# A change to a kernel

A Trainium2 kernel in Tile. Each change is traced through the code before it is run; then its result is given, and at the end why.

## The inputs

From the reference program:

~~~python
kernel_name = 'mk_adaln_d1_jaxref_r4_9b2dc8'
~~~

The reference program's inputs, by name, type and shape:

~~~text
L0_attn_x: float32 [4, 512, 512]
L0_attn_ln1_g: float32 [512]
L0_attn_ln1_b: float32 [512]
L0_attn_ln2_g: float32 [512]
L0_attn_ln2_b: float32 [512]
L0_attn_tm_decay: float32 [512]
L0_attn_tm_first: float32 [512]
L0_attn_tm_mk: float32 [1, 1, 512]
L0_attn_tm_mv: float32 [1, 1, 512]
L0_attn_tm_mr: float32 [1, 1, 512]
L0_attn_Wk: float32 [512, 512]
L0_attn_Wv: float32 [512, 512]
L0_attn_Wr: float32 [512, 512]
L0_attn_Wo: float32 [512, 512]
L0_attn_cm_mk: float32 [1, 1, 512]
L0_attn_cm_mr: float32 [1, 1, 512]
L0_attn_Wkey: float32 [2048, 512]
L0_attn_Wval: float32 [512, 2048]
L0_attn_Wcr: float32 [512, 512]
L0_ffn_Wsh_up: float32 [2, 512, 256]
L0_ffn_Wsh_down: float32 [2, 256, 512]
L0_ffn_Wrt_up: float32 [16, 512, 256]
L0_ffn_Wrt_down: float32 [16, 256, 512]
L0_ffn_W_router: float32 [512, 16]
L0_c: float32 [4, 512]
L0_wmod: float32 [512, 3072]
~~~

## The kernel

This version passes the check below.

~~~python
from contextlib import ExitStack
import concourse.bass as bass
import concourse.tile as tile
from concourse import mybir
from concourse.masks import make_identity
from concourse._compat import with_exitstack
F32 = mybir.dt.float32
I32 = mybir.dt.int32
AF = mybir.ActivationFunctionType
ALU = mybir.AluOpType
AX = mybir.AxisListType
P = 128
B, T, H = 4, 512, 512
NT = T // P
NK = H // P
FF = 4 * H
NF = FF // P
NG = FF // H
D = 256
ND = D // P
E_SH, E_RT = 2, 16
TOP = 2
N = B * T
NTT = B * NT
N_SLOT = (TOP * N - E_RT) // P + E_RT
ROWS = N_SLOT * P
EPS = 1e-5
N_ROW_TILES = 65
AHEAD = 3
NEG = -1e38
(LN1_G, LN1_B, LN2_G, LN2_B, FIRST, MK, MV, MR, CK, CR) = range(10)
(SA, CA, GA, SB, CB, GB) = range(6)
@with_exitstack
def adaln_block(
    ctx: ExitStack,
    tc: tile.TileContext,
    x: bass.AP,
    c_t: bass.AP,
    w_mod: bass.AP,
    vecs: bass.AP,
    wk_t: bass.AP,
    wv_t: bass.AP,
    wr_t: bass.AP,
    wo_t: bass.AP,
    wkey_t: bass.AP,
    wval_t: bass.AP,
    wcr_t: bass.AP,
    sh_up: bass.AP,
    sh_down: bass.AP,
    rt_up: bass.AP,
    rt_down: bass.AP,
    w_router: bass.AP,
    out: bass.AP,
):
    tc_guard = tc.manual_schedule(engines={getattr(mybir.EngineType, e) for e in ("PE", "DVE", "Activation", "Pool", "SP")})
    ctx.enter_context(tc_guard)
    nc = tc.nc
    SMALL = dict(allow_small_or_imprecise_dtypes=True)
    const = ctx.enter_context(tc.tile_pool(name="const", bufs=1))
    wpool = ctx.enter_context(tc.tile_pool(name="w", bufs=8))
    tpool = ctx.enter_context(tc.tile_pool(name="t", bufs=N_ROW_TILES))
    stat = ctx.enter_context(tc.tile_pool(name="stat", bufs=8))
    dram = ctx.enter_context(tc.tile_pool(name="dram", bufs=1, space=bass.MemoryType.DRAM))
    psum = ctx.enter_context(tc.tile_pool(name="psum", bufs=4, space=bass.MemoryType.PSUM))
    def bank(name, tag="ps"):
        return psum.tile([P, 512], F32, tag=tag, name=name)
    def row_tile(name, shape=(P, H)):
        return tpool.tile(list(shape), F32, tag="t", name=name)
    def w_tile(name):
        return wpool.tile([P, NK, H], F32, tag="w", name=name)
    def load_w(src, name, parts=1):
        w = w_tile(name)
        n = NK // parts
        rows = src.rearrange("(k p) o -> p k o", p=P)
        for i in range(parts):
            nc.sync.dma_start(w[:, i * n : (i + 1) * n, :], rows[:, i * n : (i + 1) * n, :])
        return w
    def load_mod(i, parts=1):
        return load_w(w_mod[:, i * H : (i + 1) * H], f"wmod_{i}", parts)
    def load_x(b, t, name):
        xt = row_tile(name)
        nc.sync.dma_start(xt, x[b, t * P : (t + 1) * P, :])
        return xt
    cs = const.tile([P, NK, B], F32, tag="cs", name="cs")
    nc.sync.dma_start(cs, c_t)
    vec = const.tile([P, 10, NK], F32, tag="vec", name="vec")
    nc.sync.dma_start(vec, vecs)
    x1s = [None] * B
    x1s[0] = [load_x(0, t, f"x_0_{t}") for t in range(NT)]
    wm = {CA: load_mod(CA, parts=4), SA: load_mod(SA, parts=4)}
    wk, wv = load_w(wk_t, "wk"), load_w(wv_t, "wv")
    x1s[1] = [load_x(1, t, f"x_1_{t}") for t in range(NT)]
    wr, wo = load_w(wr_t, "wr"), load_w(wo_t, "wo")
    ident = const.tile([P, P], F32, tag="ident", name="ident")
    make_identity(nc, ident)
    minus_half = const.tile([P, 1], F32, tag="mhalf", name="minus_half")
    nc.gpsimd.memset(minus_half, -0.5)
    neg = const.tile([P, 1], F32, tag="neg", name="neg")
    nc.gpsimd.memset(neg, NEG)
    ones = const.tile([P, H], F32, tag="ones", name="ones")
    nc.gpsimd.memset(ones, 1.0)
    csig = const.tile([P, NK, B], F32, tag="csig", name="csig")
    nc.scalar.activation(csig, cs, AF.Sigmoid)
    nc.vector.tensor_mul(cs, cs, csig)
    mod_d = dram.tile([6, B, H], F32, tag="mod", name="mod_d")
    def mod_products(rows):
        ps = bank(f"ps_mod_{rows[0]}", "acc")
        for k in range(NK):
            for j, i in enumerate(rows):
                nc.tensor.matmul(
                    ps[32 * j : 32 * j + B, :],
                    cs[:, k, :],
                    wm[i][:, k, :],
                    start=(k == 0),
                    stop=(k == NK - 1),
                    tile_position=(0, 32 * j),
                )
        return ps
    def mod_rows(rows, ps):
        row = row_tile(f"row_{rows[0]}")
        for j, i in enumerate(rows):
            at = slice(32 * j, 32 * j + B)
            if i in (CA, CB):
                nc.scalar.activation(row[at, :], ps[at, :], AF.Identity, bias=ones[at, 0:1])
            elif i in (SA, SB):
                nc.scalar.activation(row[at, :], ps[at, :], AF.Copy)
            else:
                mag = row_tile(f"mag_{i}")
                nc.scalar.activation(mag[at, :], ps[at, :], AF.Abs)
                nc.gpsimd.tensor_scalar(mag[at, :], mag[at, :], 0.25, None, ALU.max)
                nc.vector.tensor_scalar(row[at, :], ps[at, :], 0.0, 2.0, ALU.is_ge, ALU.mult)
                nc.vector.scalar_tensor_tensor(row[at, :], row[at, :], -1.0, mag[at, :], ALU.add, ALU.mult)
            nc.sync.dma_start(mod_d[i], row[at, :])
    def spread(i, b):
        t = row_tile(f"mod_{i}_{b}")
        nc.sync.dma_start(t, mod_d[i, b : b + 1, :].broadcast_to([P, H]))
        return t
    def spread_first(i):
        ps = bank(f"ps_first_{i}", "ps")
        if i == CA:
            nc.tensor.matmul(ps, ones[0:1, :P], ones[0:1, :], start=True, stop=False)
        for k in range(NK):
            nc.tensor.matmul(
                ps, cs[:, k, 0:1].broadcast_to([P, P]), wm[i][:, k, :], start=(k == 0 and i != CA), stop=(k == NK - 1)
            )
        return ps
    def statistics(src, name):
        st = stat.tile([P, 6], F32, tag="st", name=f"st_{name}")
        nc.vector.bn_stats(st, src)
        mv = stat.tile([P, 2], F32, tag="mv", name=f"mv_{name}")
        nc.vector.bn_aggr(mv, st)
        rstd = stat.tile([P, 1], F32, tag="rstd", name=f"rstd_{name}")
        nc.vector.tensor_scalar(rstd, mv[:, 1:2], EPS, None, ALU.add)
        nc.gpsimd.tensor_tensor(rstd, rstd, minus_half, ALU.pow)
        return mv, rstd
    def modulated(dst, src, s, gain, bias):
        mv, rstd = s
        nc.vector.scalar_tensor_tensor(dst, src, mv[:, 0:1], gain, ALU.subtract, ALU.mult)
        nc.vector.scalar_tensor_tensor(dst, dst, rstd, bias, ALU.mult, ALU.add)
    def shift_of(s, name):
        mv, rstd = s
        nm = stat.tile([P, 1], F32, tag="nm", name=f"nm_{name}")
        nc.vector.scalar_tensor_tensor(nm, mv[:, 0:1], -1.0, rstd, ALU.mult, ALU.mult)
        return nm
    def normed(src, s, name):
        mv, rstd = s
        nm = shift_of(s, name)
        n = row_tile(f"xn_{name}")
        nc.scalar.activation(n, src, AF.Identity, scale=rstd, bias=nm)
        return n
    def turned(xn, k, name, tag):
        ps = bank(f"ps_t_{name}_{k}", tag)
        for t in range(NT):
            nc.tensor.transpose(ps[:, t * P : (t + 1) * P], xn[t][:, k * P : (k + 1) * P], ident)
        return ps
    def affine(ps, k, gain, bias, name):
        hT = row_tile(f"hT_{name}_{k}", (P, T))
        nc.scalar.activation(hT, ps, AF.Identity, scale=vec[:, gain, k : k + 1], bias=vec[:, bias, k : k + 1])
        return hT
    def mixed(hT, k, m, name):
        t = row_tile(f"mix_{name}_{m}_{k}", (P, T))
        nc.scalar.activation(t, hT, AF.Copy, scale=vec[:, m, k : k + 1])
        if m == MR:
            u = row_tile(f"shift_{name}_{m}_{k}", (P, T))
            nc.scalar.activation(u, hT, AF.Copy, scale=inv[:, m - MK, k : k + 1])
            nc.gpsimd.tensor_add(t[:, 1:], t[:, 1:], u[:, : T - 1])
        else:
            nc.vector.scalar_tensor_tensor(
                t[:, 1:], hT[:, : T - 1], inv[:, m - MK, k : k + 1], t[:, 1:], ALU.mult, ALU.add
            )
        return t
    time_mixes, channel_mixes = [None] * B, [None] * B
    spreads = {}
    def time_loads(b):
        if x1s[b] is None:
            x1s[b] = [load_x(b, t, f"x_{b}_{t}") for t in range(NT)]
        spreads[b] = spread(CA, b), spread(SA, b)
    def mix_steps(xn, gain, bias, mixes, out, name, tag):
        ps = turned(xn, 0, name, tag)
        yield
        for k in range(NK):
            hT = affine(ps, k, gain, bias, name)
            for m in mixes:
                out[m].append(mixed(hT, k, m, name))
            if k + 1 < NK:
                ps = turned(xn, k + 1, name, tag)
            yield
    def time_front(b):
        xt = x1s[b]
        ca, sa = spreads.pop(b)
        s0, s1, xn = {}, {}, {}
        def a(t):
            s0[t] = statistics(xt[t], f"ln0_{b}_{t}")
        def m(t):
            modulated(xt[t], xt[t], s0[t], ca, sa)
            s1[t] = statistics(xt[t], f"ln1_{b}_{t}")
        def n(t):
            xn[t] = normed(xt[t], s1[t], f"ln1_{b}_{t}")
        a(0), a(1)
        yield
        m(0)
        yield
        m(1), n(0)
        yield
        a(2), a(3), n(1)
        yield
        m(2)
        yield
        m(3), n(2)
        yield
        n(3)
        yield
        yield
        time_mixes[b] = {i: [] for i in (MK, MV, MR)}
        yield from mix_steps(xn, LN1_G, LN1_B, (MK, MV, MR), time_mixes[b], f"ln1_{b}", "acc")
    def channel_front(b, tag):
        xt = x1s[b]
        s, xn = {}, {}
        for t in range(NT):
            s[t] = statistics(xt[t], f"ln2_{b}_{t}")
            if t >= 1:
                xn[t - 1] = normed(xt[t - 1], s[t - 1], f"ln2_{b}_{t - 1}")
            yield
        xn[NT - 1] = normed(xt[NT - 1], s[NT - 1], f"ln2_{b}_{NT - 1}")
        yield
        yield
        channel_mixes[b] = {i: [] for i in (CK, CR)}
        yield from mix_steps(xn, LN2_G, LN2_B, (CK, CR), channel_mixes[b], f"ln2_{b}", tag)
    def project(w, acts, m, ps):
        for k in range(NK):
            nc.tensor.matmul(ps, w[:, k, m * P : (m + 1) * P], acts[k], start=(k == 0), stop=(k == NK - 1))
    def project_tokens(w, acts, t, ps):
        for k in range(NK):
            nc.tensor.matmul(ps, acts[k][:, t * P : (t + 1) * P], w[:, k, :], start=(k == 0), stop=(k == NK - 1))
    rws = [None] * B
    pend = []
    def flush():
        while pend:
            pend.pop(0)()
    def exponents(b, m, ps_k):
        first = vec[:, FIRST, m : m + 1]
        p, e1, e2 = (row_tile(f"{n}_{b}_{m}", (P, T)) for n in ("p", "e1", "e2"))
        nc.vector.tensor_scalar(p, ps_k, first, NEG, ALU.add, ALU.max)
        nc.vector.scalar_tensor_tensor(e2, ps_k, first, p, ALU.add, ALU.subtract)
        nc.scalar.activation(e2, e2, AF.Exp)
        nc.scalar.activation(e1, p, AF.Exp, scale=-1.0, bias=neg)
        nc.scalar.activation(e1, e1, AF.Copy, scale=0.0)
        return p, e1, e2
    def fraction(b, m, ps_v, p, e1, e2):
        av = row_tile(f"av_{b}_{m}", (P, T))
        nc.gpsimd.tensor_add(p, e1, e2)
        nc.vector.tensor_mul(av, e2, ps_v)
        nc.gpsimd.tensor_add(av, av, e1)
        return p, av
    def gated(b, m, ps_r, p, e2):
        er = row_tile(f"er_{b}_{m}", (P, T))
        nc.scalar.activation(er, ps_r, AF.Exp, scale=-1.0)
        def divide():
            nc.vector.scalar_tensor_tensor(p, er, 1.0, p, ALU.add, ALU.mult)
            nc.vector.reciprocal(p, p)
            nc.gpsimd.tensor_mul(e2, e2, p)
        pend.append(divide)
        rws[b].append(e2)
    def k_step(b, m):
        ps = bank(f"ps_k_{b}_{m}")
        project(wk, time_mixes[b][MK], m, ps)
        yield
        out = exponents(b, m, ps)
        flush()
        return out
    def v_step(b, m, st, tag="ps"):
        ps = bank(f"ps_v_{b}_{m}", tag)
        project(wv, time_mixes[b][MV], m, ps)
        yield
        out = fraction(b, m, ps, *st)
        flush()
        return out
    def r_step(b, m, st):
        ps = bank(f"ps_r_{b}_{m}")
        project(wr, time_mixes[b][MR], m, ps)
        yield
        gated(b, m, ps, *st)
    def o_steps(b):
        flush()
        for t in range(NT):
            ps = bank(f"ps_o_{b}_{t}", "acc")
            project_tokens(wo, rws[b], t, ps)
            yield
            nc.vector.tensor_add(x1s[b][t], x1s[b][t], ps)
        rws[b] = None
    def time_first():
        b = 0
        rws[b] = []
        xt = x1s[b]
        s0 = [statistics(xt[t], f"ln0_{b}_{t}") for t in range(NT)]
        ca = spread_first(CA)
        for t in range(NT):
            nc.vector.scalar_tensor_tensor(xt[t], xt[t], s0[t][0][:, 0:1], ca, ALU.subtract, ALU.mult)
        sa = spread_first(SA)
        s1, xn = {}, {}
        for t in range(NT):
            nc.vector.scalar_tensor_tensor(xt[t], xt[t], s0[t][1], sa, ALU.mult, ALU.add)
            s1[t] = statistics(xt[t], f"ln1_{b}_{t}")
            if t >= 1:
                xn[t - 1] = normed(xt[t - 1], s1[t - 1], f"ln1_{b}_{t - 1}")
        xn[NT - 1] = normed(xt[NT - 1], s1[NT - 1], f"ln1_{b}_{NT - 1}")
        mod_rows((CA, SA), mod_products((CA, SA)))
        time_loads(1)
        wm[GA], wm[CB] = load_mod(GA), load_mod(CB)
        turns = [turned(xn, k, f"ln1_{b}", "acc") for k in range(NK)]
        hTs = []
        mx = time_mixes[b] = {i: [] for i in (MK, MV, MR)}
        kps = [bank(f"ps_k_{b}_{m}") for m in range(NK)]
        for k in range(NK):
            hTs.append(affine(turns[k], k, LN1_G, LN1_B, f"ln1_{b}"))
            mx[MK].append(mixed(hTs[k], k, MK, f"ln1_{b}"))
            for m in range(NK):
                nc.tensor.matmul(
                    kps[m], wk[:, k, m * P : (m + 1) * P], mx[MK][k], start=(k == 0), stop=(k == NK - 1)
                )
        for m in (MV, MR):
            for k in range(NK):
                mx[m].append(mixed(hTs[k], k, m, f"ln1_{b}"))
        yield
        sts = [exponents(b, m, kps[m]) for m in range(2)]
        for m in range(NK):
            st = yield from v_step(b, m, sts[m], "acc")
            if m + 2 < NK:
                sts.append(exponents(b, m + 2, kps[m + 2]))
            yield from r_step(b, m, st)
            if m == 0:
                wm[SB], wm[GB] = load_mod(SB), load_mod(GB)
        time_mixes[b] = None
        rows = (GA, CB, SB, GB)
        ps = mod_products(rows)
        yield
        flush()
        mod_rows(rows, ps)
        yield from o_steps(b)
    def time_mix(b):
        rws[b] = []
        if b + 1 < B:
            time_loads(b + 1)
        for m in range(NK):
            st = yield from k_step(b, m)
            st = yield from v_step(b, m, st)
            yield from r_step(b, m, st)
            if m == 0 and b > 1:
                yield from o_steps(b - 1)
        time_mixes[b] = None
    h3_d = dram.tile([N, H], F32, tag="h3_d", name="h3_d")
    h3s = [None] * B
    wkey, wval = {}, {}
    def load_ff(b, g):
        wkey[b, g] = load_w(wkey_t[:, g * H : (g + 1) * H], f"wkey_{b}_{g}")
        wval[b, g] = load_w(wval_t[g * H : (g + 1) * H, :], f"wval_{b}_{g}")
    def channel_mix(b):
        xk, xr = channel_mixes[b][CK], channel_mixes[b][CR]
        x1, ga = x1s[b], spread(GA, b)
        srs, xres = [], []
        for t in range(NT):
            ps = bank(f"ps_cr_{b}_{t}")
            project_tokens(wcr, xr, t, ps)
            yield
            sr = row_tile(f"sr_{b}_{t}")
            nc.scalar.activation(sr, ps, AF.Sigmoid)
            nc.gpsimd.tensor_mul(sr, sr, ga)
            srs.append(sr)
            if b == 0 and t == 1:
                yield from o_steps(B - 1)
            if t == 0:
                xres = [load_x(b, i, f"xr_{b}_{i}") for i in range(NT)]
            else:
                nc.gpsimd.tensor_mul(x1[t - 1], x1[t - 1], ga)
                nc.gpsimd.tensor_add(x1[t - 1], x1[t - 1], xres[t - 1])
        nc.gpsimd.tensor_mul(x1[NT - 1], x1[NT - 1], ga)
        nc.gpsimd.tensor_add(x1[NT - 1], x1[NT - 1], xres[NT - 1])
        kv = [bank(f"ps_kv_{b}_{t}", "acc") for t in range(NT)]
        def value(f, s):
            w = wval[b, f // NK]
            for t in range(NT):
                nc.tensor.matmul(
                    kv[t], s[:, t * P : (t + 1) * P], w[:, f % NK, :], start=(f == 0), stop=(f == NF - 1)
                )
        held = None
        for f in range(NF):
            ps = bank(f"ps_kk_{b}_{f}")
            project(wkey[b, f // NK], xk, f % NK, ps)
            yield
            s = row_tile(f"s_{b}_{f}", (P, T))
            nc.scalar.activation(s, ps, AF.Sigmoid)
            nc.vector.tensor_mul(s, s, ps)
            if held is not None:
                value(*held)
                yield
            held = (f, s)
            if f % NK == 1:
                g = f // NK + 1
                if g < NG:
                    load_ff(b, g)
                elif b + 1 < B:
                    load_ff(b + 1, 0)
        value(*held)
        yield
        for t in range(NT):
            nc.vector.tensor_mul(srs[t], srs[t], kv[t])
            nc.vector.tensor_add(x1[t], x1[t], srs[t])
        channel_mixes[b] = None
    gates = const.tile([P, TOP, NTT], F32, tag="gates", name="gates")
    picks = [const.tile([P, NTT, E_RT], F32, tag=f"pick_{i}", name=f"pick_{i}") for i in range(TOP)]
    sums = const.tile([P, NTT + 1, E_RT], F32, tag="sums", name="sums")
    slot_of = const.tile([P, TOP, NTT], F32, tag="slot_of", name="slot_of")
    row_of = const.tile([P, TOP, NTT], F32, tag="row_of", name="row_of")
    def channel_back(b):
        cb, sb = spread(CB, b), spread(SB, b)
        xt = x1s[b]
        s, xn = {}, {}
        def m(t):
            xn[t] = row_tile(f"h3r_{b}_{t}")
            modulated(xn[t], xt[t], s[t], cb, sb)
        def store(t):
            nc.sync.dma_start(h3_d[(b * NT + t) * P : (b * NT + t + 1) * P, :], xn[t])
        for t in range(NT):
            s[t] = statistics(xt[t], f"ln3_{b}_{t}")
            yield
            if t >= 1:
                m(t - 1)
                yield
            if t >= 2:
                store(t - 2)
        m(NT - 1)
        yield
        store(NT - 2), store(NT - 1)
        if b == B - 1:
            for earlier in range(b):
                rows_of(earlier)
        h3s[b] = []
        ps = turned(xn, 0, f"ln3_{b}", "ps")
        yield
        for k in range(NK):
            h = row_tile(f"h3_{b}_{k}", (P, T))
            nc.scalar.activation(h, ps, AF.Copy)
            h3s[b].append(h)
            if k + 1 < NK:
                ps = turned(xn, k + 1, f"ln3_{b}", "ps")
            yield
        ps = bank(f"ps_l_{b}")
        for k in range(NK):
            nc.tensor.matmul(
                ps[32 * k : 32 * (k + 1), :], router[:, k, :], h3s[b][k], start=True, stop=True, tile_position=(0, 32 * k)
            )
        yield
        lT = row_tile(f"lT_{b}", (P, T))
        nc.scalar.activation(lT, ps, AF.Copy)
        yield
        ps_l = bank(f"ps_lt_{b}")
        for t in range(NT):
            nc.tensor.transpose(ps_l[:, t * P : (t + 1) * P], lT[:, t * P : (t + 1) * P], ident)
        yield
        wide = [P, NT, E_RT]
        tiles = slice(b * NT, (b + 1) * NT)
        def small(name, n=NT, dtype=F32):
            return stat.tile([P, n], dtype, tag=name, name=f"{name}_{b}", bufs=1)
        def table(name):
            return stat.tile(wide, F32, tag=name, name=f"{name}_{b}", bufs=1)
        def over(t):
            return t[:, :, None].broadcast_to(wide)
        logits = table("logits")
        nc.vector.tensor_reduce(
            logits,
            ps_l.rearrange("p (t k e) -> p t k e", t=NT, k=NK)[:, :, :, :E_RT].rearrange("p t k e -> p t e k"),
            AX.X,
            ALU.add,
        )
        red, total, probs = small("red"), small("total"), table("probs")
        nc.vector.tensor_reduce(red, logits, AX.X, ALU.max)
        nc.vector.tensor_tensor(probs, logits, over(red), ALU.subtract)
        nc.scalar.activation(probs, probs, AF.Exp)
        yield
        nc.vector.tensor_reduce(total, probs, AX.X, ALU.add)
        nc.vector.reciprocal(total, total)
        nc.vector.tensor_tensor(probs, probs, over(total), ALU.mult)
        for i in range(TOP):
            top, pick = gates[:, i, tiles], picks[i][:, tiles, :]
            nc.vector.tensor_reduce(top, probs, AX.X, ALU.max)
            nc.vector.tensor_tensor(pick, probs, over(top), ALU.is_equal)
            nc.vector.tensor_tensor(pick, pick, order[:, None, :].broadcast_to(wide), ALU.mult)
            rank = small("rank")
            nc.vector.tensor_reduce(rank, pick, AX.X, ALU.max)
            nc.vector.tensor_tensor(pick, pick, over(rank), ALU.is_equal)
            if i == 0:
                nc.vector.scalar_tensor_tensor(probs, pick, -2.0, probs, ALU.mult, ALU.add)
                yield
        both = table("both")
        nc.vector.tensor_add(both, picks[0][:, tiles, :], picks[1][:, tiles, :])
        yield
        ps_n = bank(f"ps_n_{b}")
        W = NT * E_RT
        for j, mat in enumerate((ahead, ones[:, :P])):
            nc.tensor.matmul(ps_n[:, j * W : (j + 1) * W], mat, both.rearrange("p t e -> p (t e)"), start=True, stop=True)
        yield
        for t in range(NT):
            n = b * NT + t
            nc.vector.tensor_add(sums[:, n + 1, :], sums[:, n, :], ps_n[:, W + t * E_RT : W + (t + 1) * E_RT])
        place = table("place")
        nc.vector.tensor_tensor(
            place, sums[:, tiles, :], ps_n[:, :W].rearrange("p (t e) -> p t e", e=E_RT), ALU.add
        )
        pos = stat.tile([P, TOP, NT], F32, tag="pos", name=f"pos_{b}", bufs=1)
        for i in range(TOP):
            nc.vector.tensor_tensor(probs, picks[i][:, tiles, :], place, ALU.mult)
            nc.vector.tensor_reduce(pos[:, i, :], probs, AX.X, ALU.add)
        pos_i = stat.tile([P, TOP, NT], I32, tag="pos_i", name=f"pos_i_{b}", bufs=1)
        part = stat.tile([P, TOP, NT], I32, tag="part", name=f"part_{b}", bufs=1)
        nc.vector.tensor_copy(pos_i, pos)
        nc.vector.tensor_scalar(part, pos_i, 7, None, ALU.arith_shift_right)
        nc.vector.tensor_copy(slot_of[:, :, tiles], part)
        nc.vector.tensor_scalar(pos_i, pos_i, P - 1, None, ALU.bitwise_and)
        nc.vector.tensor_copy(row_of[:, :, tiles], pos_i)
        yield
    y_d = dram.tile([ROWS, H], F32, tag="y_d", name="y_d")
    def expert_tile(name):
        w = wpool.tile([P, NK * D + ND * H], F32, tag="w", name=name)
        wu = w[:, : NK * D].rearrange("p (k d) -> p k d", k=NK)
        wd = w[:, NK * D :].rearrange("p (k h) -> p k h", k=ND)
        return wu, wd
    def load_shared(e):
        wu, wd = expert_tile(f"wsh_{e}")
        nc.sync.dma_start(wu, sh_up[e].rearrange("(k p) d -> p k d", p=P))
        nc.sync.dma_start(wd, sh_down[e].rearrange("(k p) h -> p k h", p=P))
        return wu, wd
    plan = {}
    at_rows = {}
    def rows_of(b):
        for i in range(TOP):
            t = row_tile(f"at_row_{b}_{i}", (P, NT, P))
            shape = [P, NT, P]
            tiles = slice(b * NT, (b + 1) * NT)
            nc.vector.tensor_tensor(
                t, ramp[:, None, :].broadcast_to(shape), row_of[:, i, tiles, None].broadcast_to(shape), ALU.is_equal
            )
            nc.gpsimd.tensor_tensor(t, t, number[:, tiles, None].broadcast_to(shape), ALU.mult)
            at_rows[b, i] = t
    def dispatch():
        NC = TOP * NTT
        def small(name, n, dtype=F32, p=P):
            return const.tile([p, n], dtype, tag=name, name=name)
        rows_of(B - 1)
        table = row_tile("table", (P, E_RT, E_RT))
        nc.vector.tensor_tensor(
            table, sums[:, NTT, :, None].broadcast_to(square), fills[:, None, :].broadcast_to(square), ALU.is_gt
        )
        n_slots, ends, first = small("n_slots", E_RT), small("ends", E_RT), small("first", E_RT)
        nc.vector.tensor_reduce(n_slots, table, AX.X, ALU.add)
        nc.vector.tensor_tensor(table, upto, n_slots[:, None, :].broadcast_to(square), ALU.mult)
        nc.vector.tensor_reduce(ends, table, AX.X, ALU.add)
        nc.vector.tensor_sub(first, ends, n_slots)
        start = const.tile([P, TOP, NTT], F32, tag="start", name="start")
        for i in range(TOP):
            nc.vector.tensor_tensor(
                picks[i], picks[i], first[:, None, :].broadcast_to([P, NTT, E_RT]), ALU.mult
            )
            nc.vector.tensor_reduce(start[:, i, :], picks[i], AX.X, ALU.add)
        nc.vector.tensor_add(slot_of, slot_of, start)
        yield
        ps_rows = bank("ps_rows")
        for b in range(B):
            t = row_tile(f"at_slot_{b}", (P, TOP, NT, N_SLOT))
            tiles = slice(b * NT, (b + 1) * NT)
            for i in range(TOP):
                shape = [P, NT, N_SLOT]
                nc.vector.tensor_tensor(
                    t[:, i],
                    ramp[:, None, :N_SLOT].broadcast_to(shape),
                    slot_of[:, i, tiles, None].broadcast_to(shape),
                    ALU.is_equal,
                )
            if b:
                products(b - 1, held, ps_rows)
            held = t
            yield
        products(B - 1, held, ps_rows)
        behind = row_tile("behind", (1, N_SLOT // 2 + 1, E_RT))
        expert, expert_i = small("expert", N_SLOT, p=1), small("expert_i", N_SLOT, I32, p=1)
        for lo in (0, N_SLOT // 2 + 1):
            hi = min(lo + N_SLOT // 2 + 1, N_SLOT)
            shape = [1, hi - lo, E_RT]
            nc.vector.tensor_tensor(
                behind[:, : hi - lo],
                ends[0:1, None, :].broadcast_to(shape),
                ramp[0:1, lo:hi, None].broadcast_to(shape),
                ALU.is_le,
            )
            nc.vector.tensor_reduce(expert[:, lo:hi], behind[:, : hi - lo], AX.X, ALU.add)
        nc.vector.tensor_scalar(expert_i, expert, float(E_RT - 1), None, ALU.min)
        pos = small("pos_all", NC)
        nc.vector.scalar_tensor_tensor(
            pos,
            slot_of.rearrange("p i n -> p (i n)"),
            float(P),
            row_of.rearrange("p i n -> p (i n)"),
            ALU.mult,
            ALU.add,
        )
        pos_i = small("pos_all_i", NC, I32)
        nc.vector.tensor_copy(pos_i, pos)
        yield
        by_slot = row_tile("by_slot", (N_SLOT, P))
        nc.vector.tensor_copy(by_slot, ps_rows[:N_SLOT, :P])
        yield
        ps = bank("ps_token")
        nc.tensor.transpose(ps[:, :N_SLOT], by_slot, ident[:N_SLOT, :N_SLOT])
        token = small("token", N_SLOT, I32)
        nc.vector.tensor_copy(token, ps[:, :N_SLOT])
        plan.update(expert_i=expert_i, token=token, pos_i=pos_i)
        yield
    def products(b, at_slot, ps_rows):
        for i in range(TOP):
            for t in range(NT):
                nc.tensor.matmul(
                    ps_rows[:N_SLOT, :P],
                    at_slot[:, i, t, :],
                    at_rows[b, i][:, t, :],
                    start=(b == 0 and i == 0 and t == 0),
                    stop=(b == B - 1 and i == TOP - 1 and t == NT - 1),
                )
    def shared_experts(b):
        mid = []
        for wu, _ in shared:
            for m in range(ND):
                ps = bank(f"ps_up_sh_{b}_{len(mid)}")
                for k in range(NK):
                    nc.tensor.matmul(
                        ps, wu[:, k, m * P : (m + 1) * P], h3s[b][k], start=(k == 0), stop=(k == NK - 1)
                    )
                yield
                act = row_tile(f"mid_{b}_{len(mid)}", (P, T))
                nc.scalar.activation(act, ps, AF.Gelu)
                mid.append(act)
        h3s[b] = None
        for t in range(NT):
            ps = bank(f"ps_down_sh_{b}_{t}", "acc")
            for j, act in enumerate(mid):
                nc.tensor.matmul(
                    ps,
                    act[:, t * P : (t + 1) * P],
                    shared[j // ND][1][:, j % ND, :],
                    start=(j == 0),
                    stop=(j == len(mid) - 1),
                )
            yield
            add = row_tile(f"add_{b}_{t}")
            nc.vector.tensor_mul(add, ps, gbs[b])
            nc.vector.tensor_add(x1s[b][t], x1s[b][t], add)
            contribution(b, t)
    def fetch(s):
        xg = row_tile(f"xg_{s}")
        nc.gpsimd.indirect_dma_start(
            out=xg,
            out_offset=None,
            in_=h3_d,
            in_offset=bass.IndirectOffsetOnAxis(ap=plan["token"][:, s : s + 1], axis=0),
        )
        e = nc.sync.value_load(plan["expert_i"][0:1, s : s + 1], min_val=0, max_val=E_RT - 1)
        wu, wd = expert_tile(f"wrt_{s}")
        nc.sync.dma_start(wu, rt_up[bass.ds(e, 1)].rearrange("o (k p) d -> p (o k) d", p=P))
        nc.sync.dma_start(wd, rt_down[bass.ds(e, 1)].rearrange("o (k p) h -> p (o k) h", p=P))
        return xg, wu, wd
    def turn(s, xg, wu, wd):
        ps = bank(f"ps_xt_{s}")
        for k in range(NK):
            nc.tensor.transpose(ps[:, k * P : (k + 1) * P], xg[:, k * P : (k + 1) * P], ident)
        xt = row_tile(f"xt_{s}", (P, NK, P))
        nc.vector.tensor_copy(xt.rearrange("p k t -> p (k t)"), ps)
        return s, xt, wu, wd
    def up(s, xt, wu, wd):
        ps = bank(f"ps_up_{s}")
        for k in range(NK):
            nc.tensor.matmul(ps[:, :D], xt[:, k, :], wu[:, k, :], start=(k == 0), stop=(k == NK - 1))
        act = row_tile(f"act_{s}", (P, D))
        nc.scalar.activation(act, ps[:, :D], AF.Gelu)
        return s, act, wd
    def turn_mid(s, act, wd):
        ps = bank(f"ps_at_{s}", "acc")
        for j in range(ND):
            nc.tensor.transpose(ps[:, j * P : (j + 1) * P], act[:, j * P : (j + 1) * P], ident)
        at = row_tile(f"at_{s}", (P, ND, P))
        nc.vector.tensor_copy(at.rearrange("p k t -> p (k t)"), ps[:, : ND * P])
        return s, at, wd
    def down(s, at, wd):
        ps = bank(f"ps_down_{s}", "acc")
        for j in range(ND):
            nc.tensor.matmul(ps, at[:, j, :], wd[:, j, :], start=(j == 0), stop=(j == ND - 1))
        y = row_tile(f"y_{s}")
        nc.scalar.activation(y, ps, AF.Copy)
        return s, y
    def keep(s, y):
        nc.sync.dma_start(y_d[s * P : (s + 1) * P, :], y)
    def slots():
        steps = [turn, up, turn_mid, down, keep]
        flight = [None] * len(steps)
        ready = [fetch(s) for s in range(AHEAD)]
        for s in range(N_SLOT + len(steps) - 1):
            args = (s, *ready.pop(0)) if s < N_SLOT else None
            for i, step in enumerate(steps):
                done = step(*args) if args is not None else None
                args, flight[i] = flight[i], done
            if s + AHEAD < N_SLOT:
                ready.append(fetch(s + AHEAD))
    added = {}
    def contribution(b, t):
        added[b, t] = added.get((b, t), 0) + 1
        if added[b, t] == 2:
            nc.sync.dma_start(out[b, t * P : (t + 1) * P, :], x1s[b][t])
    def combine(b):
        def rows(t):
            n = b * NT + t
            ys = []
            for i in range(TOP):
                y = row_tile(f"y_{i}_{n}")
                c = i * NTT + n
                nc.gpsimd.indirect_dma_start(
                    out=y,
                    out_offset=None,
                    in_=y_d,
                    in_offset=bass.IndirectOffsetOnAxis(ap=plan["pos_i"][:, c : c + 1], axis=0),
                )
                ys.append(y)
            return ys
        got = [rows(t) for t in range(NT)]
        yield
        yield
        for t in range(NT):
            y0, y1 = got[t]
            n = b * NT + t
            nc.scalar.activation(y1, y1, AF.Copy, scale=gates[:, 1, n : n + 1])
            nc.vector.scalar_tensor_tensor(y0, y0, gates[:, 0, n : n + 1], y1, ALU.mult, ALU.add)
            nc.vector.tensor_mul(y0, y0, gbs[b])
            nc.vector.tensor_add(x1s[b][t], x1s[b][t], y0)
            yield
            contribution(b, t)
    def weave(main, back, per=1):
        for _ in main:
            for _ in range(per):
                next(back, None)
    def drain(back):
        for _ in back:
            pass
    def chained(*parts):
        for p in parts:
            yield from p()
    inv = const.tile([P, 5, NK], F32, tag="inv", name="inv")
    nc.vector.tensor_scalar(inv, vec[:, MK : CR + 1, :], -1.0, 1.0, ALU.mult, ALU.add)
    first = time_first()
    next(first)
    order = const.tile([P, E_RT], F32, tag="order", name="order")
    nc.gpsimd.iota(order, pattern=[[-1, E_RT]], base=E_RT, channel_multiplier=0, **SMALL)
    ramp = const.tile([P, P], F32, tag="ramp", name="ramp")
    nc.gpsimd.iota(ramp, pattern=[[1, P]], base=0, channel_multiplier=0, **SMALL)
    number = const.tile([P, NTT], F32, tag="number", name="number")
    nc.gpsimd.iota(number, pattern=[[P, NTT]], base=0, channel_multiplier=1, **SMALL)
    fills = const.tile([P, NTT], F32, tag="fills", name="fills")
    nc.gpsimd.iota(fills, pattern=[[P, NTT]], base=0, channel_multiplier=0, **SMALL)
    nc.gpsimd.memset(sums[:, 0, :], 0.0)
    ahead = const.tile([P, P], F32, tag="ahead", name="ahead")
    nc.gpsimd.affine_select(
        ahead, ones[:, :P], pattern=[[1, P]], base=0, channel_multiplier=-1, compare_op=ALU.is_gt, fill=0.0
    )
    square = [P, E_RT, E_RT]
    upto = const.tile(square, F32, tag="upto", name="upto")
    nc.gpsimd.affine_select(
        upto,
        ones[:, 0:1, None].broadcast_to(square),
        pattern=[[1, E_RT], [-1, E_RT]],
        base=0,
        channel_multiplier=0,
        compare_op=ALU.is_ge,
        fill=0.0,
    )
    router = const.tile([P, NK, 32], F32, tag="router", name="router")
    nc.gpsimd.memset(router, 0.0)
    back = time_front(1)
    next(back)
    weave(first, back)
    drain(back)
    nc.sync.dma_start(router[:, :, :E_RT], w_router.rearrange("(k p) e -> p k e", p=P))
    for b in range(1, B):
        if b + 1 < B:
            back = chained(lambda: time_front(b + 1))
        else:
            wcr = load_w(wcr_t, "wcr")
            load_ff(0, 0)
            back = channel_front(0, "acc")
        weave(time_mix(b), back)
        drain(back)
    for b in range(B):
        parts = []
        if b + 1 < B:
            parts.append(lambda: channel_front(b + 1, "ps"))
        if b >= 1:
            parts.append(lambda: channel_back(b - 1))
        back = chained(*parts)
        weave(channel_mix(b), back)
        drain(back)
    shared = [load_shared(e) for e in range(E_SH)]
    gbs = [spread(GB, b) for b in range(B)]
    back = chained(lambda: channel_back(B - 1), dispatch)
    for b in range(B // 2):
        weave(shared_experts(b), back, 2)
    drain(back)
    slots()
    back = chained(*[lambda b=b: combine(b) for b in (0, 1, 2, 3)])
    for b in range(B // 2, B):
        weave(shared_experts(b), back, 2)
    drain(back)
_VECS = ["ln1_g", "ln1_b", "ln2_g", "ln2_b", "tm_first", "tm_mk", "tm_mv", "tm_mr", "cm_mk", "cm_mr"]
def kernel(**inputs):
    import numpy as _np
    import concourse.bacc as _bacc
    import concourse.tile as _tile
    from concourse import mybir as _mybir
    from concourse.bass_utils import run_bass_kernel_spmd as _run
    a = {k: _np.asarray(v) for k, v in inputs.items()}
    vecs = _np.stack([a[f"L0_attn_{n}"].reshape(NK, P) for n in _VECS])
    laid = {
        "x": a["L0_attn_x"],
        "c_t": a["L0_c"].reshape(B, NK, P).transpose(2, 1, 0),
        "w_mod": a["L0_wmod"],
        "vecs": vecs.transpose(2, 0, 1),
        "wk_t": a["L0_attn_Wk"].T,
        "wv_t": a["L0_attn_Wv"].T,
        "wr_t": a["L0_attn_Wr"].T,
        "wo_t": a["L0_attn_Wo"].T,
        "wkey_t": a["L0_attn_Wkey"].T,
        "wval_t": a["L0_attn_Wval"].T,
        "wcr_t": a["L0_attn_Wcr"].T,
        "sh_up": a["L0_ffn_Wsh_up"],
        "sh_down": a["L0_ffn_Wsh_down"],
        "rt_up": a["L0_ffn_Wrt_up"],
        "rt_down": a["L0_ffn_Wrt_down"],
        "w_router": a["L0_ffn_W_router"],
    }
    nc = _bacc.Bacc("TRN2", target_bir_lowering=False, num_devices=1)
    arrays, args = {}, []
    for name, v in laid.items():
        v = _np.ascontiguousarray(v)
        arrays[f"in_{name}_dram"] = v
        dt = _mybir.dt.from_np(v.dtype)
        args.append(nc.dram_tensor(f"in_{name}_dram", v.shape, dt, kind="ExternalInput").ap())
    args.append(nc.dram_tensor("out_0_dram", (B, T, H), F32, kind="ExternalOutput").ap())
    with _tile.TileContext(nc) as tc:
        adaln_block(tc, *args)
    r = _run(nc, [arrays], core_ids=[0])
    return r.results[0]["out_0_dram"]
~~~

## The check

Each version is built for the chip and then run in the instruction-level simulator with its race detector on. The run must end, and the outputs must be finite and agree with the reference within bounds. A version can fail by a data race, a semaphore race, a deadlock, NaN or inf, wrong values, a read of memory that it has not written, or a refusal by the build. The simulator fills memory that was never written with NaN and refuses most reads of bytes that still belong to an earlier tile. Tile gives a tile its slot at its first write; tiles of one tag take their slots in the order in which the code first writes them, while other ready work may be reordered; a deadlock over slots is found when the kernel is built.

## Change 1, to the kernel above

~~~diff
--- before.py
+++ after.py
@@ -26,6 +26,7 @@
 ROWS = N_SLOT * P
 EPS = 1e-5
 N_ROW_TILES = 65
+N_FIRST = 41
 AHEAD = 3
 NEG = -1e38
 (LN1_G, LN1_B, LN2_G, LN2_B, FIRST, MK, MV, MR, CK, CR) = range(10)
@@ -150,7 +151,7 @@
         mv = stat.tile([P, 2], F32, tag="mv", name=f"mv_{name}")
         nc.vector.bn_aggr(mv, st)
         rstd = stat.tile([P, 1], F32, tag="rstd", name=f"rstd_{name}")
-        nc.vector.tensor_scalar(rstd, mv[:, 1:2], EPS, None, ALU.add)
+        nc.gpsimd.tensor_scalar(rstd, mv[:, 1:2], EPS, None, ALU.add)
         nc.gpsimd.tensor_tensor(rstd, rstd, minus_half, ALU.pow)
         return mv, rstd
     def modulated(dst, src, s, gain, bias):
@@ -160,7 +161,7 @@
     def shift_of(s, name):
         mv, rstd = s
         nm = stat.tile([P, 1], F32, tag="nm", name=f"nm_{name}")
-        nc.vector.scalar_tensor_tensor(nm, mv[:, 0:1], -1.0, rstd, ALU.mult, ALU.mult)
+        nc.gpsimd.tensor_scalar(nm, mv[:, 0:1], rstd, -1.0, ALU.mult, ALU.mult)
         return nm
     def normed(src, s, name):
         mv, rstd = s
@@ -253,10 +254,6 @@
         for k in range(NK):
             nc.tensor.matmul(ps, acts[k][:, t * P : (t + 1) * P], w[:, k, :], start=(k == 0), stop=(k == NK - 1))
     rws = [None] * B
-    pend = []
-    def flush():
-        while pend:
-            pend.pop(0)()
     def exponents(b, m, ps_k):
         first = vec[:, FIRST, m : m + 1]
         p, e1, e2 = (row_tile(f"{n}_{b}_{m}", (P, T)) for n in ("p", "e1", "e2"))
@@ -266,42 +263,35 @@
         nc.scalar.activation(e1, p, AF.Exp, scale=-1.0, bias=neg)
         nc.scalar.activation(e1, e1, AF.Copy, scale=0.0)
         return p, e1, e2
-    def fraction(b, m, ps_v, p, e1, e2):
+    def gated(b, m, ps_r, p, e1, e2):
+        er = row_tile(f"er_{b}_{m}", (P, T))
+        nc.gpsimd.tensor_add(p, e1, e2)
+        nc.scalar.activation(er, ps_r, AF.Exp, scale=-1.0)
+        return er
+    def fraction(b, m, ps_v, p, e1, e2, er):
         av = row_tile(f"av_{b}_{m}", (P, T))
-        nc.gpsimd.tensor_add(p, e1, e2)
+        nc.vector.scalar_tensor_tensor(p, er, 1.0, p, ALU.add, ALU.mult)
+        nc.vector.reciprocal(p, p)
         nc.vector.tensor_mul(av, e2, ps_v)
         nc.gpsimd.tensor_add(av, av, e1)
-        return p, av
-    def gated(b, m, ps_r, p, e2):
-        er = row_tile(f"er_{b}_{m}", (P, T))
-        nc.scalar.activation(er, ps_r, AF.Exp, scale=-1.0)
-        def divide():
-            nc.vector.scalar_tensor_tensor(p, er, 1.0, p, ALU.add, ALU.mult)
-            nc.vector.reciprocal(p, p)
-            nc.gpsimd.tensor_mul(e2, e2, p)
-        pend.append(divide)
-        rws[b].append(e2)
+        nc.gpsimd.tensor_mul(av, av, p)
+        rws[b].append(av)
     def k_step(b, m):
         ps = bank(f"ps_k_{b}_{m}")
         project(wk, time_mixes[b][MK], m, ps)
         yield
-        out = exponents(b, m, ps)
-        flush()
-        return out
-    def v_step(b, m, st, tag="ps"):
-        ps = bank(f"ps_v_{b}_{m}", tag)
-        project(wv, time_mixes[b][MV], m, ps)
-        yield
-        out = fraction(b, m, ps, *st)
-        flush()
-        return out
+        return exponents(b, m, ps)
     def r_step(b, m, st):
         ps = bank(f"ps_r_{b}_{m}")
         project(wr, time_mixes[b][MR], m, ps)
         yield
-        gated(b, m, ps, *st)
+        return gated(b, m, ps, *st)
+    def v_step(b, m, st, er, tag="ps"):
+        ps = bank(f"ps_v_{b}_{m}", tag)
+        project(wv, time_mixes[b][MV], m, ps)
+        yield
+        fraction(b, m, ps, *st, er)
     def o_steps(b):
-        flush()
         for t in range(NT):
             ps = bank(f"ps_o_{b}_{t}", "acc")
             project_tokens(wo, rws[b], t, ps)
@@ -338,23 +328,22 @@
                 nc.tensor.matmul(
                     kps[m], wk[:, k, m * P : (m + 1) * P], mx[MK][k], start=(k == 0), stop=(k == NK - 1)
                 )
-        for m in (MV, MR):
+        for m in (MR, MV):
             for k in range(NK):
                 mx[m].append(mixed(hTs[k], k, m, f"ln1_{b}"))
         yield
         sts = [exponents(b, m, kps[m]) for m in range(2)]
         for m in range(NK):
-            st = yield from v_step(b, m, sts[m], "acc")
+            er = yield from r_step(b, m, sts[m])
             if m + 2 < NK:
                 sts.append(exponents(b, m + 2, kps[m + 2]))
-            yield from r_step(b, m, st)
+            yield from v_step(b, m, sts[m], er, "acc")
             if m == 0:
                 wm[SB], wm[GB] = load_mod(SB), load_mod(GB)
         time_mixes[b] = None
         rows = (GA, CB, SB, GB)
         ps = mod_products(rows)
         yield
-        flush()
         mod_rows(rows, ps)
         yield from o_steps(b)
     def time_mix(b):
@@ -363,8 +352,8 @@
             time_loads(b + 1)
         for m in range(NK):
             st = yield from k_step(b, m)
-            st = yield from v_step(b, m, st)
-            yield from r_step(b, m, st)
+            er = yield from r_step(b, m, st)
+            yield from v_step(b, m, st, er)
             if m == 0 and b > 1:
                 yield from o_steps(b - 1)
         time_mixes[b] = None
@@ -539,6 +528,11 @@
         nc.vector.tensor_copy(row_of[:, :, tiles], pos_i)
         yield
     y_d = dram.tile([ROWS, H], F32, tag="y_d", name="y_d")
+    def clear_rest():
+        zero = row_tile("zero")
+        nc.gpsimd.memset(zero, 0.0)
+        for s in range(N_FIRST, N_SLOT):
+            nc.sync.dma_start(y_d[s * P : (s + 1) * P, :], zero)
     def expert_tile(name):
         w = wpool.tile([P, NK * D + ND * H], F32, tag="w", name=name)
         wu = w[:, : NK * D].rearrange("p (k d) -> p k d", k=NK)
@@ -632,7 +626,9 @@
         nc.tensor.transpose(ps[:, :N_SLOT], by_slot, ident[:N_SLOT, :N_SLOT])
         token = small("token", N_SLOT, I32)
         nc.vector.tensor_copy(token, ps[:, :N_SLOT])
-        plan.update(expert_i=expert_i, token=token, pos_i=pos_i)
+        used = small("used", 1, I32, p=1)
+        nc.vector.tensor_copy(used, ends[0:1, E_RT - 1 : E_RT])
+        plan.update(expert_i=expert_i, token=token, pos_i=pos_i, used=used)
         yield
     def products(b, at_slot, ps_rows):
         for i in range(TOP):
@@ -644,8 +640,7 @@
                     start=(b == 0 and i == 0 and t == 0),
                     stop=(b == B - 1 and i == TOP - 1 and t == NT - 1),
                 )
-    def shared_experts(b):
-        mid = []
+    def shared_up(b, mid, whole=False):
         for wu, _ in shared:
             for m in range(ND):
                 ps = bank(f"ps_up_sh_{b}_{len(mid)}")
@@ -653,11 +648,15 @@
                     nc.tensor.matmul(
                         ps, wu[:, k, m * P : (m + 1) * P], h3s[b][k], start=(k == 0), stop=(k == NK - 1)
                     )
-                yield
+                if not whole:
+                    yield
                 act = row_tile(f"mid_{b}_{len(mid)}", (P, T))
                 nc.scalar.activation(act, ps, AF.Gelu)
                 mid.append(act)
+                if whole:
+                    yield
         h3s[b] = None
+    def shared_down(b, mid):
         for t in range(NT):
             ps = bank(f"ps_down_sh_{b}_{t}", "acc")
             for j, act in enumerate(mid):
@@ -716,16 +715,18 @@
         return s, y
     def keep(s, y):
         nc.sync.dma_start(y_d[s * P : (s + 1) * P, :], y)
-    def slots():
+    def slots(lo, hi):
         steps = [turn, up, turn_mid, down, keep]
         flight = [None] * len(steps)
-        ready = [fetch(s) for s in range(AHEAD)]
-        for s in range(N_SLOT + len(steps) - 1):
-            args = (s, *ready.pop(0)) if s < N_SLOT else None
+        ready = [fetch(s) for s in range(lo, lo + AHEAD)]
+        for s in range(lo, hi + len(steps) - 1):
+            if s >= hi:
+                yield
+            args = (s, *ready.pop(0)) if s < hi else None
             for i, step in enumerate(steps):
                 done = step(*args) if args is not None else None
                 args, flight[i] = flight[i], done
-            if s + AHEAD < N_SLOT:
+            if s + AHEAD < hi:
                 ready.append(fetch(s + AHEAD))
     added = {}
     def contribution(b, t):
@@ -803,6 +804,7 @@
     next(back)
     weave(first, back)
     drain(back)
+    clear_rest()
     nc.sync.dma_start(router[:, :, :E_RT], w_router.rearrange("(k p) e -> p k e", p=P))
     for b in range(1, B):
         if b + 1 < B:
@@ -824,14 +826,18 @@
         drain(back)
     shared = [load_shared(e) for e in range(E_SH)]
     gbs = [spread(GB, b) for b in range(B)]
+    mids = [[] for _ in range(B)]
     back = chained(lambda: channel_back(B - 1), dispatch)
-    for b in range(B // 2):
-        weave(shared_experts(b), back, 2)
+    weave(shared_up(0, mids[0]), back, 3)
+    weave(chained(*[lambda f=f, b=b: f(b, mids[b]) for f, b in ((shared_up, 1), (shared_down, 0), (shared_down, 1))]), back, 2)
     drain(back)
-    slots()
-    back = chained(*[lambda b=b: combine(b) for b in (0, 1, 2, 3)])
-    for b in range(B // 2, B):
-        weave(shared_experts(b), back, 2)
+    ups = chained(*[lambda b=b: shared_up(b, mids[b], True) for b in (2, 3)])
+    weave(slots(0, N_FIRST), ups)
+    used = nc.values_load(plan["used"][0:1, 0:1], min_val=0, max_val=N_SLOT)
+    with tc.If(used > N_FIRST):
+        drain(slots(N_FIRST, N_SLOT))
+    back = chained(*[lambda b=b: combine(b) for b in range(B)])
+    weave(chained(lambda: ups, lambda: shared_down(2, mids[2]), lambda: shared_down(3, mids[3])), back, 2)
     drain(back)
 _VECS = ["ln1_g", "ln1_b", "ln2_g", "ln2_b", "tm_first", "tm_mk", "tm_mv", "tm_mr", "cm_mk", "cm_mr"]
 def kernel(**inputs):
~~~

### Trace

1. The hunks in order.
- `N_FIRST = 41` is added.
- `statistics` and `shift_of`: the `rstd` add and the `nm` product move from VectorE to GpSimd (stat tags `rstd`, `nm`).
- `pend`/`flush` go. `gated` now runs before `fraction`, and tiles p, e1, e2, er, av (tag `t`) change order.
- `time_first` and `time_mix`: r before v, and MR mixes before MV mixes.
- `clear_rest` is new: one `t` tile and DMAs to `y_d`.
- `used`: a [1,1] I32 const tile.
- `shared_experts` splits into `shared_up` and `shared_down`.
- `slots(lo, hi)` becomes a generator.
- The tail gets `mids`, `values_load` and a `tc.If`.

2. GpSimd operands. `nc.gpsimd.tensor_scalar(rstd, mv[:, 1:2], EPS, ...)` reads `mv`, written by `nc.vector.bn_aggr`; all of it is SBUF. `nc.gpsimd.tensor_scalar(nm, mv[:, 0:1], rstd, -1.0, ALU.mult, ALU.mult)` takes one per-partition scalar and one immediate, and gives mean*rstd*-1, the old value. Does it touch PSUM, which the PSUM page of the Trainium skill denies to GpSimd? No: `mv`, `rstd` and `nm` are `stat` tiles in SBUF. Does one GpSimd instruction read what another core wrote? Every operand starts at partition 0, so each core reads its own partitions, and Tile orders the accesses besides. Closed.

3. Algebra of the time mix. Old: av = e2*v + e1, p = e1+e2, p = (1+er)*p, av *= 1/p. New: `gated` writes p = e1+e2 and er = exp(-r). `fraction` then does `scalar_tensor_tensor(p, er, 1.0, p, ALU.add, ALU.mult)`, the reciprocal, av = e2*v, av += e1, av *= p, and appends av. The product is the same. p is overwritten only after `activation(e1, p, AF.Exp, ...)`, emitted earlier in `exponents`; Tile tracks that. PSUM is read by ACT (`ps_r`) and VectorE (`ps_v`) only; the GpSimd lines use e1, e2, p, av. Every removed `flush()` served `divide`, which is now inline before `o_steps` reads `rws`. No user of `pend` is left.

4. PSUM in `time_first`. Tag `ps` has four banks, filled by kps[0..3]. Does `r_step(b, 0, ...)` need a fifth? `sts = [exponents(b, m, kps[m]) for m in range(2)]` is emitted first and finishes reading kps[0] and kps[1]. m=0: r takes one freed bank, and after its yield `exponents(0,2)` frees kps[2]. m=1: r takes another, then `exponents(0,3)` frees kps[3]. m=2 and m=3 find free banks. v uses `acc`, whose four `turns` are already read by `affine`; the woven `time_front(1)` holds one `acc` bank at a time. No cycle.

5. Mix order. `for m in (MR, MV)` appends to `mx[m]` with k ascending, so `acts[k]` still matches. `er = yield from r_step(b, m, sts[m])` receives the new `return gated(...)`. `v_step(b, m, sts[m], er, "acc")` matches `(b, m, st, er, tag)`.

6. Tag `t`, 65 slots. At a middle trip of `time_first`: x of two batches 8, mixes at most 12, spreads 2, three sets of p/e1/e2 9, er and av 2, rws at most 4, xn of batch 1 4, temporaries 3: at most about 44. In `time_mix(2)`: x 16, two sets of mixes 24, rws 4, step tiles 5, xn 4, spreads 2, temporaries 3: 58. rws[1] is consumed in the m=0 trip, before most of mixes 3 exist. Neither reaches 65, and `zero` adds one until its six DMAs finish.

7. Tag `t` at the end. While `channel_back(3)` runs: x 16, gbs 4, h3s[0..2] 12, mids[0] 4, cb and sb 2, h3r 4, six `at_rows`, h3s[3] 4: 52. Later, without cb, sb, h3r and h3s[0], but with mids[1] 4 and two more `at_rows`: about 48, plus table, at_slot (two), behind, by_slot, add. During `slots`: 16 + 4 + h3s 8 + mids 8 + about 12 in flight = 48. During the combine, which opens one batch's eight `y` tiles at a time: at most 16 + 4 + 8 + 4 + 8 + few = 42. All fit.

8. Banks under `weave(shared_up(0, mids[0]), back, 3)`. A main `ps` bank stays open over three back steps. `channel_back` has 8 yields before `turned(0)`, which lands in step 9. The fourth main yield covers steps 10 to 12: each reads the previous `turned` bank and opens the next. In order the banks are t0, M, t1, t2, then t3 in t0's place, already read. M is read when main resumes. No cycle. `ps_rows` opens in step 23 and is read in step 28. Main yields 1 to 4 cover steps 1 to 12 and `shared_up(1)` covers 13 to 20, so `shared_down(0)` covers 21 to 28 and uses `acc`. No pressure on `ps`.

9. Generators at the tail. `slots(0, 41)` loops s = 0 to 44 and yields at 41, 42, 43, 44. Four `next(ups)` run four units of `shared_up(2, ..., True)`, each with its Gelu emitted before the yield, so no bank stays open. Resuming `ups` through `lambda: ups` sets `h3s[2] = None` and gives four units for batch 3, then `shared_down(2)` and `(3)`. Main has 12 yields, back gets 24 steps, and `combine` has 6 yields times 4 = 24. `drain(back)` finishes it. `added` reaches 2 once per (b, t), after both additions in program order.

10. Slot ranges. N_SLOT = (4096-16)//128 + 16 = 31 + 16 = 47. First trips: fetches 0, 1, 2; s=0 turns slot 0 and fetches 3; s=37 fetches 40; s=38 fetches none since 41 < 41 is false; s=44 keeps slot 40. In the If: fetches 41, 42, 43, then 44 to 46, and s runs to 50, where slot 46 is kept. `ready` never pops empty. Weights: at fetch(s+3), five tiles not yet consumed by `down`, two shared, one new: 8 of 8. The first generator is exhausted before the If, so the second starts with only the shared two live.

11. Who writes `y_d` before the gather? Rows of slots 0 to 40 come from `keep`. Rows 41 to 46 are zeroed by `clear_rest`, called after `y_d` exists, and overwritten inside the If when `used > 41`. Used slots are numbered 0 to used-1, since `pos` is the first slot plus place. If used <= 41 no `pos_i` points past row 41*128-1; otherwise slots 41 to 46 are all computed. Are zeroing and keep ordered? The DMA page of the Trainium skill gives no order between DMAs on one queue, so a semaphore is needed; both go through the Tile DRAM tile `y_d`, which supplies it. `combine` reads the same tile and waits for zeroes, first keeps and the If.

12. `used` is written by `tensor_copy(used, ends[0:1, E_RT - 1 : E_RT])`, a cumulative count on partition 0, at most 47 and within `max_val=N_SLOT`. `dispatch` has ended by `drain(back)`, so `plan["used"]` exists by name. The If is a Tile block scheduled as one unit; its tiles are created and consumed within it. Whether `values_load` or an If under `manual_schedule` has further builder conditions is not in the printed lines.

13. Space per partition: t 133120, w 65536, const about 10464 including 32 for `used`, stat about 2240: 211360 against about 212,800. It fits, with 32 bytes of growth.

14. No fault stands. The riskiest new access is the gather from `y_d` after a block that may be skipped; it closes on `for s in range(N_FIRST, N_SLOT)` in `clear_rest` together with the If covering the same range. Remaining doubt lies with the builder's handling of the If. The forecast is a pass.

Verdict before the run: it passes the check (chance of passing: 80 in 100).

### Result

The version passed the check. It also gave the right result on a Trainium2 chip.

## Why change 1 passed

A near version deadlocked:

~~~text
DeadlockException: Deadlock detected!
Tile ps_xt_41_5486 (needed by I-5437, BassTileConditionalBlock from kernel.py::834) is waiting for a slot of tag 'ps' of pool 'psum' (bufs=4); only 1 of that tag's slots is held (by ps_up_sh_2_3_5417), but this control-flow block can't start until as many are free as its body uses.
If the tiles on a line above must be live at the same time, raise bufs= for their tag or give some of them another tag.
  line 874, in kernel: with _tile.TileContext(nc) as tc:
~~~

From that version to this one:

~~~diff
--- before.py
+++ after.py
@@ -641,5 +641,5 @@
                     stop=(b == B - 1 and i == TOP - 1 and t == NT - 1),
                 )
-    def shared_up(b, mid):
+    def shared_up(b, mid, whole=False):
         for wu, _ in shared:
             for m in range(ND):
@@ -649,8 +649,11 @@
                         ps, wu[:, k, m * P : (m + 1) * P], h3s[b][k], start=(k == 0), stop=(k == NK - 1)
                     )
-                yield
+                if not whole:
+                    yield
                 act = row_tile(f"mid_{b}_{len(mid)}", (P, T))
                 nc.scalar.activation(act, ps, AF.Gelu)
                 mid.append(act)
+                if whole:
+                    yield
         h3s[b] = None
     def shared_down(b, mid):
@@ -829,5 +832,5 @@
     weave(chained(*[lambda f=f, b=b: f(b, mids[b]) for f, b in ((shared_up, 1), (shared_down, 0), (shared_down, 1))]), back, 2)
     drain(back)
-    ups = chained(*[lambda b=b: shared_up(b, mids[b]) for b in (2, 3)])
+    ups = chained(*[lambda b=b: shared_up(b, mids[b], True) for b in (2, 3)])
     weave(slots(0, N_FIRST), ups)
     used = nc.values_load(plan["used"][0:1, 0:1], min_val=0, max_val=N_SLOT)
~~~

The new `tc.If(used > N_FIRST)` block is the likeliest place to break. The message gives the deciding rule: a control-flow block cannot start until as many slots of a tag are free as its body uses. The body runs `slots(N_FIRST, N_SLOT)`, six slots, each opening `ps_xt` and `ps_up` of tag `ps`. That is twelve tiles over four bufs, so by that rule all four must be free.

`weave(slots(0, N_FIRST), ups)` advances `ups` four times, once for each `yield` at s = 41 to 44. In the near version `shared_up` yields between the matmuls and the Gelu. After the fourth advance `ps_up_sh_2_3` is therefore written but unread, and its Gelu is emitted only when `ups` resumes, after the block. The message names exactly that tile as holder and `ps_xt_41` as the tile that waits.

Here `shared_up(b, mids[b], True)` takes `if whole: yield` after `nc.scalar.activation(act, ps, AF.Gelu)`, so each pause leaves its bank's last read already emitted.

The skipped block is safe as well: `clear_rest` zeroes the rows of slots 41 to 46, and when `used` exceeds 41 the block computes them.

The trace in hindsight. Step 9 decided it: "each with its Gelu emitted before the yield, so no bank stays open". It did not know the rule that makes this decisive, that a block waits for free slots, and step 14 ranked the gather from `y_d` as the riskiest access instead.

Step 7 is false in "During `slots`: 16 + 4 + h3s 8 + mids 8 + about 12 in flight = 48". Only the four units of batch 2 are advanced before the block, and the mids of batches 0 and 1 are already used up, so mids are at most 4 and the sum is 44; it still fits in 65. Its earlier "about 48" also counts too much: once the last two `at_rows` exist, `shared_up(1)` has read h3s[1], so that sum is 44 too.

Step 12 left the builder's handling of `values_load` and the If open; the build, the simulator and the chip run settle that for this kernel. The body's own path (`used` above 41) is not shown to have run.

To carry over. When generators are woven up to a runtime If, check which PSUM tile each paused generator still holds unread at the block's start: in this case the block needed every slot of tag `ps` to be free.
